# A change to a kernel

A Trainium2 kernel in Tile. Each change is traced through the code before it is run; then its result is given, and at the end why.

## The inputs

From the reference program:

~~~python
kernel_name = 'mk_sandwich_d2_jaxref_r4_773f9b'
~~~

The reference program's inputs, by name, type and shape:

~~~text
L0_attn_hidden_states: float32 [4, 512, 512]
L0_attn_in_proj_w: float32 [1024, 512]
L0_attn_gate_proj_w: float32 [1024, 512]
L0_attn_out_proj_w: float32 [512, 1024]
L0_attn_conv_weight: float32 [1024, 4]
L0_attn_conv_bias: float32 [1024]
L0_attn_dt_w: float32 [16, 64]
L0_attn_dt_b: float32 [16]
L0_attn_A_log: float32 [16, 64]
L0_attn_B: float32 [16, 64]
L0_attn_C: float32 [16, 64]
L0_attn_D: float32 [16, 64]
L0_ffn_gate_weight: float32 [8, 512]
L0_ffn_gate_up_weights: float32 [8, 704, 512]
L0_ffn_down_weights: float32 [8, 512, 352]
L0_ffn_shared_gate_up: float32 [1408, 512]
L0_ffn_shared_down: float32 [512, 704]
L1_attn_Wq: float32 [512, 2048]
L1_attn_Wk: float32 [512, 2048]
L1_attn_Wv: float32 [512, 2048]
L1_attn_Wa: float32 [512, 16]
L1_attn_ba: float32 [16]
L1_attn_Wb: float32 [512, 16]
L1_attn_bb: float32 [16]
L1_attn_Wg: float32 [512, 2048]
L1_attn_Wo: float32 [2048, 512]
L1_attn_qcw: float32 [2048, 4]
L1_attn_qcb: float32 [2048]
L1_attn_kcw: float32 [2048, 4]
L1_attn_kcb: float32 [2048]
L1_attn_vcw: float32 [2048, 4]
L1_attn_vcb: float32 [2048]
L1_attn_ln_w: float32 [128]
L1_attn_ln_b: float32 [128]
L1_ffn_switch_w: float32 [8, 262144]
L1_ffn_switch_b: float32 [8]
L1_ffn_w1: float32 [8, 32, 32]
L1_ffn_b1: float32 [8, 32]
L1_ffn_w2: float32 [8, 32, 32]
L1_ffn_b2: float32 [8, 32]
L1_ffn_w3: float32 [512, 512]
L1_ffn_b3: float32 [512]
~~~

## The kernel

This version passes the check below.

~~~python
from contextlib import ExitStack
import numpy as np
import concourse.bass as bass
import concourse.tile as tile
from concourse import mybir
from concourse._compat import with_exitstack
F32 = mybir.dt.float32
AF = mybir.ActivationFunctionType
ALU = mybir.AluOpType
AX = mybir.AxisListType
P = 128
B, S, D = 4, 512, 512
NT = B * S // P
TPB = S // P
KD = D // P
EPS = 1e-5
CI, H1 = 1024, 16
NCT = CI // P
E, F, NX = 8, 352, 10
FCH = [(0, 128), (128, 128), (256, 96)]
H2, CP = 16, P + 1
NPAIR = H2 // 2
LEVELS = [2, 4, 8, 16, 32, 64]
E2, HD = 8, 32
def _constants():
    i = np.arange(P)
    eye = np.eye(P)
    parts = {"ident": eye, "neg": -eye}
    row, col = i[:, None], i[None, :]
    parts["first"] = (col % 2 == 1) & (row == col - 1)
    parts["levels"] = np.concatenate(
        [((row // s) % 2 == 1) & (col // s == row // s - 1) for s in LEVELS], axis=1
    )
    dpad = np.zeros((P, TPB, CP))
    dpad[i, :, i + 1] = 1.0
    parts["dpad"] = dpad.reshape(P, -1)
    parts["block"] = row // HD == col // HD
    parts["ones"] = np.ones((P, P))
    parts["key"] = np.broadcast_to(E - np.arange(E), (P, E))
    pad1 = np.zeros((P, TPB, CP))
    pad1[:, :, 0] = 1.0
    parts["pad1"] = pad1.reshape(P, -1)
    at, n = {}, 0
    for name, a in parts.items():
        at[name] = (n, n + a.shape[1])
        n += a.shape[1]
    sel = np.zeros((H1, NCT, P))
    for ct in range(NCT):
        for half in range(2):
            sel[2 * ct + half, ct, half * 64 : (half + 1) * 64] = 1.0
    packed = np.concatenate([np.asarray(a, np.float32) for a in parts.values()], axis=1)
    return packed, at, sel.reshape(H1, -1).astype(np.float32)
CONST, AT, SEL = _constants()
@with_exitstack
def network(ctx: ExitStack, tc: tile.TileContext, a: dict, out: bass.AP, last: int = 4):
    nc = tc.nc
    glob = ctx.enter_context(tc.tile_pool(name="glob", bufs=1))
    small = ctx.enter_context(tc.tile_pool(name="small", bufs=4))
    psum = ctx.enter_context(tc.tile_pool(name="psum", bufs=1, space=bass.MemoryType.PSUM))
    dram = ctx.enter_context(tc.tile_pool(name="dram", bufs=2, space=bass.MemoryType.DRAM))
    def ps(tag, shape=(P, 512)):
        return psum.tile(list(shape), F32, tag=tag, name=tag, bufs={"mm": 3, "tr": 3, "sq": 2}[tag])
    x_in = a["x"].rearrange("(i p) d -> i p d", p=P)
    x = [glob.tile([P, D], F32, tag=f"x{i}", name=f"x{i}") for i in range(NT)]
    for i in range(TPB):
        nc.sync.dma_start(x[i], x_in[i])
    const = glob.tile([P, CONST.shape[1]], F32, tag="const", name="const")
    nc.scalar.dma_start(const, a["const"])
    for i in range(TPB, NT):
        nc.sync.dma_start(x[i], x_in[i])
    def c(name):
        lo, hi = AT[name]
        return const[:, lo:hi]
    ident, ones = c("ident"), c("ones")
    mhalf = glob.tile([P, 1], F32, tag="mhalf", name="mhalf")
    nc.gpsimd.memset(mhalf, -0.5)
    def stats(srcs, eps, tag):
        n = len(srcs)
        mv = small.tile([P, n, 2], F32, tag=f"mv{tag}", name="mv")
        for j, src in enumerate(srcs):
            st = small.tile([P, 6], F32, tag="st", name="st")
            nc.vector.bn_stats(st, src)
            nc.vector.bn_aggr(mv[:, j, :], st)
        rs = small.tile([P, n], F32, tag=f"rs{tag}", name="rs")
        nc.gpsimd.tensor_scalar(rs, mv[:, :, 1], eps, None, ALU.add)
        nc.gpsimd.tensor_tensor(rs, rs, mhalf.to_broadcast([P, n]), ALU.pow)
        return mv, rs
    def normalise(dst, src, mv, rs, j):
        nc.vector.tensor_scalar(
            dst, src, mv[:, j, 0:1], rs[:, j : j + 1], ALU.subtract, ALU.mult
        )
    def transposed(dst, src, i):
        tp = ps("tr")
        for k in range(KD):
            nc.tensor.transpose(tp[:, k * P : (k + 1) * P], src[:, k * P : (k + 1) * P], ident)
        nc.scalar.copy(dst[:, :, i * P : (i + 1) * P], tp.rearrange("p (k t) -> p k t", k=KD))
    def norm_transposed(pool, dst, b):
        tiles = [x[b * TPB + i] for i in range(TPB)]
        mv, rs = stats(tiles, EPS, "x")
        for i in range(TPB):
            xn = pool.tile([P, D], F32, tag="xn", name="xn", bufs=2)
            normalise(xn, tiles[i], mv, rs, i)
            transposed(dst, xn, i)
    def residual(pool, i, y):
        mv, rs = stats([y], EPS, "r")
        yn = pool.tile([P, D], F32, tag="xn", name="yn", bufs=2)
        normalise(yn, y, mv, rs, 0)
        nc.gpsimd.tensor_tensor(x[i], x[i], yn, ALU.add)
    def project(dst, w, xT, n=KD):
        for k in range(n):
            nc.tensor.matmul(dst, lhsT=w(k), rhs=xT[:, k, :], start=k == 0, stop=k == n - 1)
    def conv_silu(pool, dst, p, w, bias):
        cv = pool.tile([P, S], F32, tag="cv", name="cv", bufs=2)
        nc.scalar.activation(cv, p, AF.Identity, bias=bias, scale=w[:, 3:4])
        for j in range(1, 4):
            nc.vector.scalar_tensor_tensor(
                cv[:, j:], p[:, : S - j], w[:, 3 - j : 4 - j], cv[:, j:], ALU.mult, ALU.add
            )
        sg = pool.tile([P, S], F32, tag="sg", name="sg", bufs=2)
        nc.scalar.activation(sg, cv, AF.Sigmoid)
        nc.gpsimd.tensor_tensor(dst, cv, sg, ALU.mult)
    def top2(pool, logits, g):
        def t(tag, shape):
            return pool.tile(shape, F32, tag=tag, name=tag, bufs=1)
        def bc(v):
            return v.unsqueeze(2).to_broadcast([P, g, E])
        key = c("key").unsqueeze(1).to_broadcast([P, g, E])
        m = t("t2m", [P, g])
        nc.vector.tensor_reduce(m, logits, AX.X, ALU.max)
        e = t("t2e", [P, g, E])
        nc.vector.tensor_tensor(e, logits, bc(m), ALU.subtract)
        nc.scalar.activation(e, e, AF.Exp)
        ri = t("t2r", [P, g])
        nc.vector.tensor_reduce(ri, e, AX.X, ALU.add)
        nc.vector.reciprocal(ri, ri)
        hots, cur = [], e
        for k in range(2):
            mk = t(f"t2mk{k}", [P, g])
            nc.vector.tensor_reduce(mk, cur, AX.X, ALU.max)
            kk = t(f"t2kk{k}", [P, g, E])
            nc.vector.tensor_tensor(kk, cur, bc(mk), ALU.is_equal)
            nc.vector.tensor_tensor(kk, kk, key, ALU.mult)
            km = t(f"t2km{k}", [P, g])
            nc.vector.tensor_reduce(km, kk, AX.X, ALU.max)
            hot = t(f"t2h{k}", [P, g, E])
            nc.vector.tensor_tensor(hot, kk, bc(km), ALU.is_equal)
            hots.append(hot)
            if k == 0:
                cur = t("t2c", [P, g, E])
                nc.vector.scalar_tensor_tensor(cur, hot, -2.0, e, ALU.mult, ALU.add)
        return e, ri, hots
    def state_space():
        with tc.tile_pool(name="w1", bufs=1) as wp, tc.tile_pool(name="s1", bufs=2) as sp:
            prm = wp.tile([P, a["p1"].shape[1]], F32, tag="prm", name="prm")
            nc.scalar.dma_start(prm, a["p1"])
            sel = wp.tile([H1, NCT * P], F32, tag="sel", name="sel")
            nc.scalar.dma_start(sel, a["sel"])
            w_in = wp.tile([P, KD, CI], F32, tag="w_in", name="w_in")
            w_gate = wp.tile([P, KD, CI], F32, tag="w_gate", name="w_gate")
            w_out = wp.tile([P, NCT, D], F32, tag="w_out", name="w_out")
            for w, name in ((w_in, "w_in"), (w_gate, "w_gate")):
                src = a[name].rearrange("(k p) c -> p k c", p=P)
                for k in range(KD):
                    nc.scalar.dma_start(w[:, k, :], src[:, k, :])
            src = a["w_out"].rearrange("(k p) d -> p k d", p=P)
            for k in range(0, NCT, 2):
                nc.scalar.dma_start(w_out[:, k : k + 2, :], src[:, k : k + 2, :])
            cw = prm[:, 0:32].rearrange("p (c k) -> p c k", k=4)
            cb, al, Bc, Cc, Dc = (prm[:, 32 + 8 * j : 40 + 8 * j] for j in range(5))
            dtw = prm[:, 72:200].rearrange("p (c h) -> p c h", h=H1)
            dtb = prm[:H1, 200:201]
            A = wp.tile([P, NCT], F32, tag="A", name="A")
            nc.scalar.activation(A, al, AF.Exp)
            nc.vector.tensor_scalar(A, A, -1.0, None, ALU.mult)
            for b in range(B):
                xT = sp.tile([P, KD, S], F32, tag="xT", name="xT")
                norm_transposed(sp, xT, b)
                X = []
                for ct in range(NCT):
                    p = ps("mm")
                    project(p, lambda k: w_in[:, k, ct * P : (ct + 1) * P], xT)
                    xc = sp.tile([P, S], F32, tag="X", name="X", bufs=12)
                    conv_silu(sp, xc, p, cw[:, ct, :], cb[:, ct : ct + 1])
                    X.append(xc)
                zp = ps("sq")[:H1, :]
                for ct in range(NCT):
                    nc.tensor.matmul(
                        zp, lhsT=dtw[:, ct, :], rhs=X[ct], start=ct == 0, stop=ct == NCT - 1
                    )
                dt = softplus(sp, zp, dtb)
                G = []
                for ct in range(NCT):
                    p = ps("mm")
                    project(p, lambda k: w_gate[:, k, ct * P : (ct + 1) * P], xT)
                    g = sp.tile([P, S], F32, tag="G", name="G", bufs=10)
                    nc.scalar.activation(g, p, AF.Sigmoid)
                    G.append(g)
                for ct in range(NCT):
                    one = slice(ct, ct + 1)
                    dp = ps("tr")
                    nc.tensor.matmul(
                        dp, lhsT=sel[:, ct * P : (ct + 1) * P], rhs=dt, start=True, stop=True
                    )
                    da = sp.tile([P, S], F32, tag="da", name="da")
                    nc.scalar.activation(da, dp, AF.Exp, scale=A[:, one])
                    u = sp.tile([P, S], F32, tag="u", name="u")
                    nc.vector.scalar_tensor_tensor(u, dp, Bc[:, one], X[ct], ALU.mult, ALU.mult)
                    st = sp.tile([P, S], F32, tag="state", name="state")
                    nc.vector.tensor_tensor_scan(st, da, u, 0.0, ALU.mult, ALU.add)
                    dx = sp.tile([P, S], F32, tag="dx", name="dx")
                    nc.scalar.activation(dx, X[ct], AF.Identity, scale=Dc[:, one])
                    nc.vector.scalar_tensor_tensor(dx, st, Cc[:, one], dx, ALU.mult, ALU.add)
                    nc.gpsimd.tensor_tensor(G[ct], dx, G[ct], ALU.mult)
                for i in range(TPB):
                    po = ps("sq")
                    for ct in range(NCT):
                        nc.tensor.matmul(
                            po,
                            lhsT=G[ct][:, i * P : (i + 1) * P],
                            rhs=w_out[:, ct, :],
                            start=ct == 0,
                            stop=ct == NCT - 1,
                        )
                    residual(sp, b * TPB + i, po)
    def softplus(pool, zp, bias):
        def t(tag):
            return pool.tile([H1, S], F32, tag=tag, name=tag, bufs=1)
        z, w, s, q, r = t("sz"), t("sw"), t("ss"), t("sq_"), t("sr")
        nc.vector.tensor_scalar(z, zp, bias, None, ALU.add)
        nc.scalar.activation(w, zp, AF.Abs, bias=bias)
        nc.scalar.activation(w, w, AF.Exp, scale=-1.0)
        nc.vector.tensor_scalar(s, w, 2.0, None, ALU.add)
        nc.vector.reciprocal(s, s)
        nc.vector.tensor_tensor(s, s, w, ALU.mult)
        nc.vector.tensor_tensor(q, s, s, ALU.mult)
        nc.vector.tensor_scalar(r, q, 1.0 / 17.0, None, ALU.mult)
        for n in (15, 13, 11, 9, 7, 5, 3):
            nc.vector.scalar_tensor_tensor(r, r, 1.0 / n, q, ALU.add, ALU.mult)
        nc.vector.scalar_tensor_tensor(r, r, 1.0, s, ALU.add, ALU.mult)
        nc.vector.tensor_scalar(z, z, 0.0, 0.5, ALU.max, ALU.mult)
        nc.vector.tensor_tensor(r, r, z, ALU.add)
        dt = pool.tile([H1, S], F32, tag="dt", name="dt", bufs=2)
        nc.vector.tensor_scalar(dt, r, 2.0, None, ALU.mult)
        return dt
    def experts():
        with tc.tile_pool(name="w2", bufs=2) as wp, tc.tile_pool(name="s2", bufs=1) as sp:
            wr = sp.tile([P, KD, E], F32, tag="wr", name="wr")
            nc.scalar.dma_start(wr, a["wr"].rearrange("p (k e) -> p k e", k=KD))
            def weights(j):
                gu = wp.tile([P, KD, 2 * F], F32, tag="gu", name="gu")
                src = a["gu"][j].rearrange("(k p) f -> p k f", p=P)
                for k in range(0, KD, 2):
                    nc.sync.dma_start(gu[:, k : k + 2, :], src[:, k : k + 2, :])
                dn = wp.tile([P, len(FCH), D], F32, tag="dn", name="dn")
                for f, (lo, n) in enumerate(FCH):
                    nc.sync.dma_start(dn[:n, f, :], a["dn"][j, lo : lo + n, :])
                return gu, dn
            xT = [sp.tile([P, KD, S], F32, tag=f"xT{b}", name=f"xT{b}") for b in range(B)]
            y = [sp.tile([P, D], F32, tag=f"y{i}", name=f"y{i}") for i in range(NT)]
            for b in range(B):
                norm_transposed(sp, xT[b], b)
            lg = ps("sq")[:, : NT * E]
            for i in range(NT):
                for k in range(KD):
                    nc.tensor.matmul(
                        lg[:, i * E : (i + 1) * E],
                        lhsT=xT[i // TPB][:, k, (i % TPB) * P : (i % TPB + 1) * P],
                        rhs=wr[:, k, :],
                        start=k == 0,
                        stop=k == KD - 1,
                    )
            e, ri, hots = top2(sp, lg.rearrange("p (i e) -> p i e", e=E), NT)
            comb = sp.tile([P, NT, E], F32, tag="comb", name="comb")
            nc.vector.tensor_tensor(comb, hots[0], hots[1], ALU.add)
            nc.vector.tensor_tensor(comb, comb, e, ALU.mult)
            nc.vector.tensor_tensor(
                comb, comb, ri.unsqueeze(2).to_broadcast([P, NT, E]), ALU.mult
            )
            for j in range(NX):
                gu, dn = weights(j)
                for b in range(B):
                    act = sp.tile([P, len(FCH), S], F32, tag="act", name="act", bufs=2)
                    for f, (lo, n) in enumerate(FCH):
                        pg, pu = ps("mm"), ps("mm")
                        project(pg[:n], lambda k: gu[:, k, lo : lo + n], xT[b])
                        project(pu[:n], lambda k: gu[:, k, F + lo : F + lo + n], xT[b])
                        sl = sp.tile([P, S], F32, tag="sl", name="sl", bufs=3)
                        nc.scalar.activation(sl[:n], pg[:n], AF.Silu)
                        nc.vector.tensor_tensor(act[:n, f, :], sl[:n], pu[:n], ALU.mult)
                    for t in range(TPB):
                        i = b * TPB + t
                        pd = ps("tr")
                        for f, (lo, n) in enumerate(FCH):
                            nc.tensor.matmul(
                                pd,
                                lhsT=act[:n, f, t * P : (t + 1) * P],
                                rhs=dn[:n, f, :],
                                start=f == 0,
                                stop=f == len(FCH) - 1,
                            )
                        if j == 0:
                            nc.scalar.copy(y[i], pd)
                        elif j == 1:
                            nc.vector.tensor_tensor(y[i], y[i], pd, ALU.add)
                        else:
                            nc.vector.scalar_tensor_tensor(
                                y[i], pd, comb[:, i, j - 2 : j - 1], y[i], ALU.mult, ALU.add
                            )
                        if j == NX - 1:
                            residual(sp, i, y[i])
    def delta_rule():
        with (
            tc.tile_pool(name="w3", bufs=2) as wp,
            tc.tile_pool(name="b3", bufs=1) as bp,
            tc.tile_pool(name="s3", bufs=2) as sp,
            tc.tile_pool(name="r3", bufs=4) as rp,
        ):
            prm = bp.tile([P, a["p3"].shape[1]], F32, tag="prm3", name="prm3")
            nc.scalar.dma_start(prm, a["p3"])
            cw = prm[:, 0:192].rearrange("p (j h k) -> p j h k", j=3, k=4)
            cb = prm[:, 192:240].rearrange("p (j h) -> p j h", j=3)
            lnw, lnb = prm[:, 240:241], prm[:, 241:242]
            wab = prm[:, 242 : 242 + KD * 32].rearrange("p (k h) -> p k h", k=KD)
            ba, bb = prm[:H2, 370:371], prm[:1, 371:387]
            def chunk(v):
                return v.rearrange("p (c t) -> p c t", c=TPB)
            def one(v, cc):
                return v[:, cc * P : (cc + 1) * P]
            def every(v):
                return v.unsqueeze(1).to_broadcast([P, TPB, P])
            def decays(xT):
                zp = ps("sq")[:H2, :]
                project(zp, lambda k: wab[:, k, 0:H2], xT)
                al = bp.tile([H2, TPB, CP], F32, tag="al", name="al")
                nc.gpsimd.memset(al[:, :, 0:1], 0.0)
                nc.scalar.activation(al[:, :, 1:], chunk(zp), AF.Sigmoid, bias=ba)
                ga = bp.tile([H2, TPB * CP], F32, tag="ga", name="ga")
                flat = al.rearrange("h c t -> h (c t)")
                nc.vector.tensor_tensor_scan(ga, flat, c("pad1")[:H2], 0.0, ALU.mult, ALU.add)
                dd = dram.tile([2, H2, TPB * CP], F32, tag="dd", name="dd")
                nc.sync.dma_start(dd[0], flat)
                nc.sync.dma_start(dd[1], ga)
                bps = ps("sq")[:, : TPB * H2]
                for i in range(TPB):
                    dst = bps[:, i * H2 : (i + 1) * H2]
                    for k in range(KD):
                        nc.tensor.matmul(
                            dst,
                            lhsT=xT[:, k, i * P : (i + 1) * P],
                            rhs=wab[:, k, H2:],
                            start=k == 0,
                            stop=False,
                        )
                    nc.tensor.matmul(dst, lhsT=ones[:1, :], rhs=bb, start=False, stop=True)
                nb = bp.tile([P, TPB, H2], F32, tag="nb", name="nb", bufs=2)
                nc.scalar.activation(
                    nb, bps.rearrange("p (i h) -> p i h", h=H2), AF.Sigmoid
                )
                nc.vector.tensor_scalar(nb, nb, -1.0 / P, None, ALU.mult)
                return dd, nb
            def prepare(h, w, xT, dd, nb):
                ag = sp.tile([P, 2, TPB * CP], F32, tag="ag", name="ag")
                nc.sync.dma_start(ag, dd[:, h, :].unsqueeze(0).to_broadcast([P, 2, TPB * CP]))
                al, g = ag[:, 0, :], ag[:, 1, :].rearrange("p (c t) -> p c t", c=TPB)
                qk = sp.tile([P, 2, S], F32, tag="qk", name="qk")
                vT = rp.tile([P, S], F32, tag="vT", name="vT")
                for j, dst in ((1, qk[:, 0, :]), (0, qk[:, 1, :]), (2, vT)):
                    p = ps("mm")
                    project(p, lambda k: w[:, k, j, :], xT)
                    conv_silu(sp, dst, p, cw[:, j, h, :], cb[:, j, h : h + 1])
                kT, qT = qk[:, 0, :], qk[:, 1, :]
                d1 = sp.tile([P, TPB, CP], F32, tag="d1", name="d1", bufs=1)
                nc.gpsimd.tensor_tensor(
                    d1,
                    c("dpad").rearrange("p (c t) -> p c t", c=TPB),
                    nb[:, :, h : h + 1].to_broadcast([P, TPB, CP]),
                    ALU.mult,
                )
                m = sp.tile([P, TPB, CP], F32, tag="m", name="m")
                nc.vector.tensor_tensor_scan(
                    m.rearrange("p c t -> p (c t)"),
                    al,
                    d1.rearrange("p c t -> p (c t)"),
                    0.0,
                    ALU.mult,
                    ALU.add,
                )
                lt = sp.tile([P, TPB, P], F32, tag="lt", name="lt")
                pt = rp.tile([P, TPB, P], F32, tag="pt", name="pt")
                for dst, rhs, off in ((lt, kT, 0), (pt, qT, 1)):
                    p = ps("mm")
                    for cc in range(TPB):
                        nc.tensor.matmul(
                            one(p, cc), lhsT=one(kT, cc), rhs=one(rhs, cc), start=True, stop=True
                        )
                    nc.vector.tensor_tensor(dst, chunk(p), m[:, :, off : off + P], ALU.mult)
                kq = rp.tile([P, 2, TPB - 1, P], F32, tag="kq", name="kq")
                for j, v in enumerate((kT, qT)):
                    nc.gpsimd.tensor_tensor(
                        kq[:, j], chunk(v)[:, 1:, :], g[:, 1:, j : j + P], ALU.mult
                    )
                gc = rp.tile([P, TPB], F32, tag="gc", name="gc")
                nc.gpsimd.tensor_copy(gc, g[:, :, P])
                p = ps("tr")
                for cc in range(TPB - 1):
                    nc.tensor.transpose(one(p, cc), one(kT, cc), ident)
                kt = rp.tile([P, TPB - 1, P], F32, tag="kt", name="kt")
                nc.vector.tensor_tensor(
                    kt,
                    chunk(p)[:, : TPB - 1, :],
                    m[:, : TPB - 1, P:CP].to_broadcast([P, TPB - 1, P]),
                    ALU.mult,
                )
                yi = rp.tile([P, TPB, P], F32, tag="yi", name="yi")
                nc.gpsimd.tensor_tensor(yi, lt, every(c("first")), ALU.mult)
                nc.gpsimd.tensor_tensor(yi, yi, every(ident), ALU.add)
                return lt, yi, (vT, pt, kq, gc, kt, yi)
            def invert(both):
                def product(lhsT, rhs):
                    p = ps("tr")
                    for cc in range(TPB):
                        nc.tensor.matmul(
                            one(p, cc), lhsT=lhsT[:, cc, :], rhs=rhs[:, cc, :], start=True, stop=True
                        )
                    return chunk(p)
                for n in range(len(LEVELS)):
                    mask = every(one(c("levels"), n))
                    xs, vs = [], []
                    for lt, yi in both:
                        xi = sp.tile([P, TPB, P], F32, tag="xi", name="xi")
                        p = ps("tr")
                        for cc in range(TPB):
                            nc.tensor.transpose(one(p, cc), yi[:, cc, :], ident)
                        nc.scalar.copy(xi, chunk(p))
                        xs.append(xi)
                    for (lt, yi), xi in zip(both, xs):
                        vi = sp.tile([P, TPB, P], F32, tag="vi", name="vi")
                        nc.vector.tensor_tensor(vi, product(lt, xi), mask, ALU.mult)
                        vs.append(vi)
                    for (lt, yi), vi in zip(both, vs):
                        nc.vector.tensor_tensor(yi, yi, product(vi, yi), ALU.add)
            def recur(heads):
                o = sp.tile([P, TPB, 2, P], F32, tag="o", name="o")
                st = None
                for cc in range(TPB):
                    def pair(fill):
                        p = ps("sq")[:, : 2 * P].rearrange("p (j d) -> p j d", j=2)
                        for j in range(2):
                            terms = fill(j, *heads[j])
                            for n, (lhsT, rhs) in enumerate(terms):
                                nc.tensor.matmul(
                                    p[:, j, :],
                                    lhsT=lhsT,
                                    rhs=rhs,
                                    start=n == 0,
                                    stop=n == len(terms) - 1,
                                )
                        return p
                    def from_state(j, kq, which):
                        return [] if st is None else [(kq[:, which, cc - 1, :], st[:, j, :])]
                    r = sp.tile([P, 2, P], F32, tag="r", name="r")
                    nc.scalar.copy(
                        r,
                        pair(
                            lambda j, vT, pt, kq, gc, kt, yi: [
                                *from_state(j, kq, 0),
                                (one(vT, cc), c("neg")),
                            ]
                        ),
                    )
                    u = sp.tile([P, 2, P], F32, tag="u", name="u")
                    nc.vector.tensor_copy(
                        u, pair(lambda j, vT, pt, kq, gc, kt, yi: [(yi[:, cc, :], r[:, j, :])])
                    )
                    if cc < TPB - 1:
                        p = pair(lambda j, vT, pt, kq, gc, kt, yi: [(kt[:, cc, :], u[:, j, :])])
                        new = sp.tile([P, 2, P], F32, tag="S", name="S")
                        if st is None:
                            nc.vector.tensor_copy(new, p)
                        else:
                            for j in range(2):
                                nc.vector.scalar_tensor_tensor(
                                    new[:, j, :],
                                    st[:, j, :],
                                    heads[j][3][:, cc : cc + 1],
                                    p[:, j, :],
                                    ALU.mult,
                                    ALU.add,
                                )
                    nc.scalar.copy(
                        o[:, cc],
                        pair(
                            lambda j, vT, pt, kq, gc, kt, yi: [
                                *from_state(j, kq, 1),
                                (pt[:, cc, :], u[:, j, :]),
                            ]
                        ),
                    )
                    st = new
                return o
            def finish(o, pair, ws, wos, xT, y):
                rows = [(cc, j) for cc in range(TPB) for j in range(2)]
                mv, rs = stats([o[:, cc, j, :] for cc, j in rows], EPS / P, "o")
                for n, (cc, j) in enumerate(rows):
                    normalise(o[:, cc, j, :], o[:, cc, j, :], mv, rs, n)
                gated = []
                for j in range(2):
                    p = ps("mm")
                    project(p, lambda k: ws[j][:, k, 3, :], xT)
                    gt = sp.tile([P, S], F32, tag="gt", name="gt", bufs=1)
                    nc.scalar.activation(gt, p, AF.Sigmoid)
                    p = ps("tr")
                    for cc in range(TPB):
                        nc.tensor.transpose(one(p, cc), o[:, cc, j, :], ident)
                    oT = sp.tile([P, S], F32, tag="oT", name="oT", bufs=3)
                    nc.scalar.activation(oT, p, AF.Identity, bias=lnb, scale=lnw)
                    nc.gpsimd.tensor_tensor(oT, oT, gt, ALU.mult)
                    gated.append(oT)
                for i in range(TPB):
                    p = ps("mm")
                    for j in range(2):
                        nc.tensor.matmul(
                            p, lhsT=one(gated[j], i), rhs=wos[j], start=j == 0, stop=j == 1
                        )
                    if pair == 0:
                        nc.scalar.copy(y[i], p)
                    else:
                        nc.vector.tensor_tensor(y[i], y[i], p, ALU.add)
            for b in range(B):
                xT = bp.tile([P, KD, S], F32, tag="xT3", name="xT3")
                norm_transposed(bp, xT, b)
                dd, nb = decays(xT)
                y = [bp.tile([P, D], F32, tag=f"y3{i}", name=f"y3{i}") for i in range(TPB)]
                for pair in range(NPAIR):
                    ws, wos, heads = [], [], []
                    for j in range(2):
                        h = 2 * pair + j
                        w = wp.tile([P, KD, 4, P], F32, tag="wh", name="wh", bufs=3)
                        nc.sync.dma_start(
                            w.rearrange("p k j d -> p k (j d)"),
                            a["wh"][h].rearrange("(k p) c -> p k c", p=P),
                        )
                        wo = wp.tile([P, D], F32, tag="wo", name="wo", bufs=3)
                        nc.sync.dma_start(wo, a["wo"][h * P : (h + 1) * P, :])
                        ws.append(w)
                        wos.append(wo)
                        heads.append(prepare(h, w, xT, dd, nb))
                    invert([head[:2] for head in heads])
                    finish(recur([head[2] for head in heads]), pair, ws, wos, xT, y)
                for i in range(TPB):
                    residual(bp, b * TPB + i, y[i])
    def sequence_experts():
        with (
            tc.tile_pool(name="w4", bufs=1) as wp,
            tc.tile_pool(name="s4", bufs=2) as sp,
        ):
            w12 = wp.tile([P, 2, E2, HD], F32, tag="w12", name="w12")
            nc.scalar.dma_start(w12, a["w12"].rearrange("p (j e f) -> p j e f", j=2, e=E2))
            b12 = wp.tile([P, 2, E2], F32, tag="b12", name="b12")
            nc.scalar.dma_start(b12, a["b12"].rearrange("p (j e) -> p j e", j=2))
            w_o = wp.tile([P, KD, D], F32, tag="w4o", name="w4o")
            nc.scalar.dma_start(w_o, a["w4"].rearrange("(k p) d -> p k d", p=P))
            rows = wp.tile([1, B * E2 + D], F32, tag="rows", name="rows")
            nc.scalar.dma_start(rows, a["rows"])
            z = [wp.tile([P, TPB, D], F32, tag=f"z{b}", name=f"z{b}") for b in range(B)]
            zT = [wp.tile([P, KD, S], F32, tag=f"zT{b}", name=f"zT{b}") for b in range(B)]
            for b in range(B):
                tiles = [x[b * TPB + i] for i in range(TPB)]
                mv, rs = stats(tiles, EPS, "x")
                for i in range(TPB):
                    normalise(z[b][:, i, :], tiles[i], mv, rs, i)
                    transposed(zT[b], z[b][:, i, :], i)
            part = wp.tile([P, B, E2], F32, tag="part", name="part")
            for e in range(E2):
                sw = sp.tile([P, TPB, D], F32, tag="sw", name="sw", bufs=3)
                nc.sync.dma_start(sw, a["sw"][e].rearrange("(i p d) -> p i d", p=P, d=D))
                for b in range(B):
                    prod = sp.tile([P, TPB * D], F32, tag="prod", name="prod", bufs=1)
                    nc.vector.scalar_tensor_tensor(
                        prod,
                        z[b].rearrange("p i d -> p (i d)"),
                        1.0,
                        sw.rearrange("p i d -> p (i d)"),
                        ALU.mult,
                        ALU.mult,
                        accum_out=part[:, b, e : e + 1],
                    )
            n = B * E2
            lg = ps("sq")[:, :n]
            nc.tensor.matmul(
                lg, lhsT=ones, rhs=part.rearrange("p b e -> p (b e)"), start=True, stop=False
            )
            nc.tensor.matmul(lg, lhsT=ones[:1, :], rhs=rows[:, :n], start=False, stop=True)
            ex, ri, hots = top2(sp, lg.rearrange("p (b e) -> p b e", e=E2), B)
            hot = wp.tile([P, B, 2, E2], F32, tag="hot", name="hot")
            gate = wp.tile([P, B, 2], F32, tag="gate", name="gate")
            for k in range(2):
                nc.vector.tensor_copy(hot[:, :, k, :], hots[k])
                tmp = wp.tile([P, B, E2], F32, tag="gtmp", name="gtmp")
                nc.vector.tensor_tensor(tmp, hots[k], ex, ALU.mult)
                nc.vector.tensor_reduce(gate[:, :, k], tmp, AX.X, ALU.add)
                nc.vector.tensor_tensor(gate[:, :, k], gate[:, :, k], ri, ALU.mult)
            hot8 = hot.rearrange("p b k e -> p (b k) e")
            gate8 = gate.rearrange("p b k -> p (b k)")
            G = 2 * B
            wblk, bias = [], []
            for j in range(2):
                acc = wp.tile([P, G, HD], F32, tag=f"wacc{j}", name="wacc")
                for e in range(E2):
                    pick = hot8[:, :, e : e + 1].to_broadcast([P, G, HD])
                    src = w12[:, j, e, :].unsqueeze(1).to_broadcast([P, G, HD])
                    if e == 0:
                        nc.vector.tensor_tensor(acc, src, pick, ALU.mult)
                    else:
                        term = wp.tile([P, G, HD], F32, tag="wterm", name="wterm", bufs=2)
                        nc.gpsimd.tensor_tensor(term, src, pick, ALU.mult)
                        nc.vector.tensor_tensor(acc, acc, term, ALU.add)
                if j == 1:
                    nc.vector.tensor_tensor(
                        acc, acc, gate8.unsqueeze(2).to_broadcast([P, G, HD]), ALU.mult
                    )
                blk = wp.tile([P, G, P], F32, tag=f"wblk{j}", name="wblk")
                block = c("block").rearrange("p (n f) -> p n f", f=HD)
                for g in range(G):
                    nc.vector.tensor_tensor(
                        blk[:, g, :].rearrange("p (n f) -> p n f", f=HD),
                        block,
                        acc[:, g, :].unsqueeze(1).to_broadcast([P, P // HD, HD]),
                        ALU.mult,
                    )
                tmp = wp.tile([P, G, E2], F32, tag="btmp", name="btmp")
                nc.vector.tensor_tensor(
                    tmp, hot8, b12[:, j, :].unsqueeze(1).to_broadcast([P, G, E2]), ALU.mult
                )
                bs = wp.tile([P, G], F32, tag=f"bias{j}", name="bias")
                nc.vector.tensor_reduce(bs, tmp, AX.X, ALU.add)
                wblk.append(blk)
                bias.append(bs)
            nc.vector.tensor_tensor(bias[1], bias[1], gate8, ALU.mult)
            b2 = wp.tile([P, B], F32, tag="b2", name="b2")
            nc.vector.tensor_reduce(
                b2, bias[1].rearrange("p (b k) -> p b k", k=2), AX.X, ALU.add
            )
            for b in range(B):
                ot = sp.tile([P, KD, S], F32, tag="ot", name="ot")
                for ct in range(KD):
                    po = ps("tr")
                    for k in range(2):
                        g = 2 * b + k
                        ph = ps("mm")
                        nc.tensor.matmul(
                            ph, lhsT=wblk[0][:, g, :], rhs=zT[b][:, ct, :], start=True, stop=True
                        )
                        hh = sp.tile([P, S], F32, tag="hh", name="hh", bufs=3)
                        nc.scalar.activation(hh, ph, AF.Gelu, bias=bias[0][:, g : g + 1])
                        nc.tensor.matmul(
                            po, lhsT=wblk[1][:, g, :], rhs=hh, start=k == 0, stop=k == 1
                        )
                    nc.vector.scalar_tensor_tensor(
                        ot[:, ct, :], po, b2[:, b : b + 1], zT[b][:, ct, :], ALU.add, ALU.add
                    )
                for i in range(TPB):
                    p = ps("sq")
                    for k in range(KD):
                        nc.tensor.matmul(
                            p,
                            lhsT=ot[:, k, i * P : (i + 1) * P],
                            rhs=w_o[:, k, :],
                            start=k == 0,
                            stop=False,
                        )
                    nc.tensor.matmul(p, lhsT=ones[:1, :], rhs=rows[:, n:], start=False, stop=True)
                    residual(sp, b * TPB + i, p)
    for block in (state_space, experts, delta_rule, sequence_experts)[:last]:
        block()
    out_v = out.rearrange("(i p) d -> i p d", p=P)
    for i in range(NT):
        nc.sync.dma_start(out_v[i], x[i])
def _by_channel(v, n):
    return v.reshape(n, P, -1).transpose(1, 0, 2).reshape(P, -1)
def _arrays(t):
    f = np.float32
    p1 = np.zeros((P, 201), f)
    p1[:, 0:32] = _by_channel(t["L0_attn_conv_weight"], NCT)
    for j, name in enumerate(("conv_bias", "A_log", "B", "C", "D")):
        p1[:, 32 + 8 * j : 40 + 8 * j] = _by_channel(t[f"L0_attn_{name}"].reshape(CI), NCT)
    dtw = t["L0_attn_dt_w"].reshape(CI)
    for ct in range(NCT):
        for half in range(2):
            r = slice(half * 64, half * 64 + 64)
            p1[r, 72 + ct * H1 + 2 * ct + half] = dtw[ct * P + half * 64 :][:64]
    p1[:H1, 200] = t["L0_attn_dt_b"]
    shared = t["L0_ffn_shared_gate_up"].T
    gu = np.empty((NX, D, 2 * F), f)
    dn = np.empty((NX, F, D), f)
    for j in range(2):
        gu[j, :, :F] = shared[:, j * F : (j + 1) * F]
        gu[j, :, F:] = shared[:, 2 * F + j * F : 2 * F + (j + 1) * F]
        dn[j] = t["L0_ffn_shared_down"].T[j * F : (j + 1) * F]
    gu[2:] = t["L0_ffn_gate_up_weights"].transpose(0, 2, 1)
    dn[2:] = t["L0_ffn_down_weights"].transpose(0, 2, 1)
    p3 = np.zeros((P, 387), f)
    for j, n in enumerate("qkv"):
        p3[:, 64 * j : 64 * j + 64] = _by_channel(t[f"L1_attn_{n}cw"], H2)
        p3[:, 192 + 16 * j : 208 + 16 * j] = _by_channel(t[f"L1_attn_{n}cb"], H2)
    p3[:, 240], p3[:, 241] = t["L1_attn_ln_w"], t["L1_attn_ln_b"]
    p3[:, 242:370] = _by_channel(
        np.concatenate([t["L1_attn_Wa"], t["L1_attn_Wb"]], axis=1), KD
    )
    p3[:H2, 370] = t["L1_attn_ba"]
    p3[0, 371:387] = t["L1_attn_bb"]
    wh = np.stack([t[f"L1_attn_W{n}"].reshape(D, H2, P) for n in "qkvg"], axis=2)
    w12 = np.stack([t["L1_ffn_w1"].transpose(2, 0, 1), t["L1_ffn_w2"].transpose(2, 0, 1)], axis=1)
    b12 = np.stack([t["L1_ffn_b1"].T, t["L1_ffn_b2"].T], axis=1)
    rows = np.concatenate([np.tile(t["L1_ffn_switch_b"], B), t["L1_ffn_b3"]])[None, :]
    arrays = {
        "x": t["L0_attn_hidden_states"].reshape(B * S, D),
        "const": CONST,
        "sel": SEL,
        "p1": p1,
        "w_in": t["L0_attn_in_proj_w"].T,
        "w_gate": t["L0_attn_gate_proj_w"].T,
        "w_out": t["L0_attn_out_proj_w"].T,
        "wr": _by_channel(t["L0_ffn_gate_weight"].T, KD),
        "gu": gu,
        "dn": dn,
        "p3": p3,
        "wh": wh.transpose(1, 0, 2, 3).reshape(H2, D, 4 * P),
        "wo": t["L1_attn_Wo"],
        "sw": t["L1_ffn_switch_w"],
        "w12": np.tile(w12.reshape(HD, -1), (P // HD, 1)),
        "b12": np.tile(b12.reshape(HD, -1), (P // HD, 1)),
        "w4": t["L1_ffn_w3"].T,
        "rows": rows,
    }
    return {k: np.ascontiguousarray(v) for k, v in arrays.items()}
def kernel(last=4, **inputs):
    import concourse.bacc as bacc
    from concourse.bass_utils import run_bass_kernel_spmd
    arrays = _arrays({k: np.asarray(v) for k, v in inputs.items()})
    nc = bacc.Bacc("TRN2", target_bir_lowering=False, num_devices=1)
    aps = {
        k: nc.dram_tensor(f"in_{k}", v.shape, mybir.dt.from_np(v.dtype), kind="ExternalInput").ap()
        for k, v in arrays.items()
    }
    out = nc.dram_tensor("out", (B * S, D), F32, kind="ExternalOutput").ap()
    with tile.TileContext(nc) as tc:
        network(tc, aps, out, last)
    r = run_bass_kernel_spmd(nc, [{f"in_{k}": v for k, v in arrays.items()}], core_ids=[0])
    return r.results[0]["out"].reshape(B, S, D)
~~~

## The check

Each version is built for the chip and then run in the instruction-level simulator with its race detector on. The run must end, and the outputs must be finite and agree with the reference within bounds. A version can fail by a data race, a semaphore race, a deadlock, NaN or inf, wrong values, a read of memory that it has not written, or a refusal by the build. The simulator fills memory that was never written with NaN and refuses most reads of bytes that still belong to an earlier tile. Tile gives a tile its slot at its first write; tiles of one tag take their slots in the order in which the code first writes them, while other ready work may be reordered; a deadlock over slots is found when the kernel is built.

## Change 1, to the kernel above

~~~diff
--- before.py
+++ after.py
@@ -439,8 +439,8 @@
                         vs.append(vi)
                     for (lt, yi), vi in zip(both, vs):
                         nc.vector.tensor_tensor(yi, yi, product(vi, yi), ALU.add)
-            def recur(heads):
-                o = sp.tile([P, TPB, 2, P], F32, tag="o", name="o")
+                    yield
+            def recur(heads, o):
                 st = None
                 for cc in range(TPB):
                     def pair(fill):
@@ -497,7 +497,7 @@
                         ),
                     )
                     st = new
-                return o
+                    yield
             def finish(o, pair, ws, wos, xT, y):
                 rows = [(cc, j) for cc in range(TPB) for j in range(2)]
                 mv, rs = stats([o[:, cc, j, :] for cc, j in rows], EPS / P, "o")
@@ -526,27 +526,41 @@
                         nc.scalar.copy(y[i], p)
                     else:
                         nc.vector.tensor_tensor(y[i], y[i], p, ALU.add)
+            def in_turns(*parts):
+                parts = list(parts)
+                while parts:
+                    parts = [p for p in parts if next(p, parts) is not parts]
+            before = None
             for b in range(B):
                 xT = bp.tile([P, KD, S], F32, tag="xT3", name="xT3")
                 norm_transposed(bp, xT, b)
                 dd, nb = decays(xT)
                 y = [bp.tile([P, D], F32, tag=f"y3{i}", name=f"y3{i}") for i in range(TPB)]
-                for pair in range(NPAIR):
-                    ws, wos, heads = [], [], []
-                    for j in range(2):
-                        h = 2 * pair + j
-                        w = wp.tile([P, KD, 4, P], F32, tag="wh", name="wh", bufs=3)
-                        nc.sync.dma_start(
-                            w.rearrange("p k j d -> p k (j d)"),
-                            a["wh"][h].rearrange("(k p) c -> p k c", p=P),
-                        )
-                        wo = wp.tile([P, D], F32, tag="wo", name="wo", bufs=3)
-                        nc.sync.dma_start(wo, a["wo"][h * P : (h + 1) * P, :])
-                        ws.append(w)
-                        wos.append(wo)
-                        heads.append(prepare(h, w, xT, dd, nb))
-                    invert([head[:2] for head in heads])
-                    finish(recur([head[2] for head in heads]), pair, ws, wos, xT, y)
+                for pair in range(NPAIR + 1):
+                    now, parts = None, []
+                    if pair < NPAIR:
+                        ws, wos, heads = [], [], []
+                        for j in range(2):
+                            h = 2 * pair + j
+                            w = wp.tile([P, KD, 4, P], F32, tag="wh", name="wh", bufs=3)
+                            nc.sync.dma_start(
+                                w.rearrange("p k j d -> p k (j d)"),
+                                a["wh"][h].rearrange("(k p) c -> p k c", p=P),
+                            )
+                            wo = wp.tile([P, D], F32, tag="wo", name="wo", bufs=3)
+                            nc.sync.dma_start(wo, a["wo"][h * P : (h + 1) * P, :])
+                            ws.append(w)
+                            wos.append(wo)
+                            heads.append(prepare(h, w, xT, dd, nb))
+                        now = ([head[2] for head in heads], pair, ws, wos, xT, y)
+                        parts.append(invert([head[:2] for head in heads]))
+                    if before:
+                        o = sp.tile([P, TPB, 2, P], F32, tag="o", name="o")
+                        parts.append(recur(before[0], o))
+                    in_turns(*parts)
+                    if before:
+                        finish(o, *before[1:])
+                    before = now
                 for i in range(TPB):
                     residual(bp, b * TPB + i, y[i])
     def sequence_experts():
~~~

### Trace

1. The diff, hunk by hunk.
- `invert`: a `yield` after each of the six levels makes it a generator. Tags `xi`, `vi` and PSUM tag `tr` are unchanged.
- `recur(heads, o)`: the `o` tile is now allocated by the caller.
- `recur` end: `yield` after `st = new` replaces `return o`. Tags `r`, `u`, `S` and PSUM tag `sq` are unchanged.
- New `in_turns` and `before = None`.
- Pair loop: `range(NPAIR + 1)`, nine trips. Each trip prepares pair p, interleaves `invert` of pair p with `recur` of pair p-1, and then runs `finish` of pair p-1. Tags `wh` and `wo` keep `bufs=3`; the `r3` pool keeps `bufs=4`.

2. Does `in_turns` run every generator to its end? `parts = [p for p in parts if next(p, parts) is not parts]` uses the old list as the exhaustion sentinel, because the name is rebound only after the comprehension ends. Each `yield` gives None, which is not the list, so the part stays. `invert` gives six yields and `recur` four; the seventh and fifth calls return the sentinel and drop them. On trip 0 only `invert` runs; on trip 8 only `recur`. All the instructions are traced.

3. Does a generator see names that have moved by the time it resumes? `both` and `heads` are arguments, so they are fixed per generator. The lambdas in `recur` capture `cc`, `r`, `u` and `st`, but `pair(...)` calls them at once, inside the same turn. On cc=3 `new` keeps its older value and `st = new` has no later reader. `ws, wos, heads` are new lists on each trip, and the tuple `now` holds the old ones. This closes.

4. Is `o` written before `finish` reads it? `o = sp.tile(...)` precedes `recur(before[0], o)`; four turns write `o[:, cc]` for cc=0..3 with `nc.scalar.copy`. `in_turns` returns only after that, and `finish(o, *before[1:])` then normalises the eight rows. The argument order matches: `before[1:]` is pair, ws, wos, xT, y. No byte of `o` is unwritten.

5. The per-head tiles in `r3`: `vT`, `pt`, `kq`, `gc`, `kt`, `yi`, four slots each. At trip 1, heads 0 and 1 still await `recur`, while heads 2 and 3 are prepared: four live tiles per tag, four slots. At trip 2, heads 4 and 5 take the slots of heads 0 and 1, whose last readers were traced at trip 1 in `recur`. The count fits exactly.

6. The `lt` tag in `s3`, two slots: heads 2p and 2p+1 are last read by `invert` of the same trip, which ends before the next `prepare`. `qk` and `ag` are read only inside `prepare`. `xT3` and the `y3` tiles have one slot, and trip 8 drains the last pair of each batch before the next `xT3` is written; `before = now` leaves None there. These close.

7. The weight tiles: `w = wp.tile([P, KD, 4, P], F32, tag="wh", name="wh", bufs=3)`. Their readers are `project(p, lambda k: w[:, k, j, :], xT)` in `prepare` for j = 1, 0, 2, and `project(p, lambda k: ws[j][:, k, 3, :], xT)` in `finish`. So a head's `wh` tile lives until the gate projection of its own pair. Run by hand with b=0:
- Trip 0: head 0 to slot 0, head 1 to slot 1. `before` is None, so no `finish` runs. Both stay live.
- Trip 1: head 2 to slot 2. Head 3 needs a fourth tile; it must wait for head 0 to be released.
- Head 0's last reader is the gate projection of `finish` for pair 0, traced at the end of trip 1.
Before the change, `finish` of pair 0 was traced ahead of head 2's load, so two tiles were held and the third slot served prefetch.

8. Can the waiting DMA simply be overtaken by `finish` of pair 0, since other ready work may be reordered? Its data chain does not need head 3: `recur` of pair 0 reads the heads 0 and 1 tiles, and `stats` and `normalise` read `o`. But its gate projection writes `p = ps("mm")`. Tiles of one tag are first written in code order, and `prepare` of head 3 writes `mm` tiles earlier in the code: three for k, q, v and two for `lt` and `pt`. The first of these is written by `project` from `w` of head 3, which has not been loaded. So:
- head 3's `wh` DMA waits for the release of head 0's tile;
- that release waits for the gate matmuls of `finish` for pair 0;
- those matmuls write an `mm` tile that comes after head 3's `mm` tiles in tag order;
- head 3's first `mm` tile waits for head 3's `wh` DMA.
The three `mm` slots do not help, since the order of first writes is what binds. The cycle is closed.

9. Does anything release head 0 otherwise? Only slice j=3 is outstanding, but a release depends on all accessors of the tile, and one DMA loads all four slices. Nothing copies that slice away. The cycle stands on every schedule.

10. `wo`, also three slots: head 3's `wo` waits for head 0's, read by the last matmuls of `finish` for pair 0. `prepare` does not read `wo`, so this alone makes no cycle through `mm`; it is a second wait on the same `finish`.

11. PSUM and operands: `invert` uses `tr` and `recur` uses `sq`; the banks are distinct by tag, and no new operand form or tile size appears. The pool sums do not grow, so space refuses nothing.

12. Weighing: the Python control flow, the `o` tile and the `r3` counts close. The `wh` tag with four live tiles in three slots closes a cycle through the `mm` order at trip 1 of the first batch, independently of timing. It should be met while the kernel is built, before any value or race can be checked. The forecast is a deadlock over slots.

Verdict before the run: it deadlocks (chance of passing: 4 in 100).

### Result

The version deadlocked.

~~~text
DeadlockException: Deadlock detected!
Tile wh_5354 (needed by I-5355, InstDMACopy from kernel.py::546) is waiting for a slot of tag 'wh' (without tag= or offset=, a tile's tag is its name) of pool 'w3' (bufs=3); all of that tag's slots are held by wh_4877, wh_4956, wh_5275.
Tile wo_5356 (needed by I-5357, InstDMACopy from kernel.py::551) is waiting for a slot of tag 'wo' (without tag= or offset=, a tile's tag is its name) of pool 'w3' (bufs=3); all of that tag's slots are held by wo_4879, wo_4958, wo_5277.
Tile al_14157 (needed by I-14158, InstMemset from kernel.py::335) is waiting for a slot of tag 'al' (without tag= or offset=, a tile's tag is its name) of pool 'b3' (bufs=1); all of that tag's slots are held by al_9499.
Tile ag_5924 (needed by I-5925, InstDMACopy from kernel.py::363) is waiting for a slot of tag 'ag' (without tag= or offset=, a tile's tag is its name) of pool 's3' (bufs=2); all of that tag's slots are held by ag_5358, ag_5845.
Tile d1_6454 (needed by I-6455, InstTensorTensor from kernel.py::373) is waiting for a slot of tag 'd1' (without tag= or offset=, a tile's tag is its name) of pool 's3' (bufs=1); all of that tag's slots are held by d1_5967.
If the tiles on a line above must be live at the same time, raise bufs= for their tag or give some of them another tag.
  line 761, in kernel: with tile.TileContext(nc) as tc:
~~~

## Trying a fix

Steps 7 to 9 found this fault: wh_5354 is head 3's tile, and wh_4877, wh_4956 and wh_5275 are those of heads 0, 1 and 2. The gate slice needs its own tile, so that `prepare` alone holds `wh`; four whole tiles would cost 8192 bytes more per partition.

~~~diff
--- before.py
+++ after.py
@@ -507,5 +507,5 @@
                 for j in range(2):
                     p = ps("mm")
-                    project(p, lambda k: ws[j][:, k, 3, :], xT)
+                    project(p, lambda k: ws[j][:, k, :], xT)
                     gt = sp.tile([P, S], F32, tag="gt", name="gt", bufs=1)
                     nc.scalar.activation(gt, p, AF.Sigmoid)
@@ -543,12 +543,14 @@
                         for j in range(2):
                             h = 2 * pair + j
-                            w = wp.tile([P, KD, 4, P], F32, tag="wh", name="wh", bufs=3)
+                            w = wp.tile([P, KD, 3, P], F32, tag="wh", name="wh", bufs=3)
+                            src = a["wh"][h].rearrange("(k p) c -> p k c", p=P)
                             nc.sync.dma_start(
-                                w.rearrange("p k j d -> p k (j d)"),
-                                a["wh"][h].rearrange("(k p) c -> p k c", p=P),
+                                w.rearrange("p k j d -> p k (j d)"), src[:, :, : 3 * P]
                             )
+                            wg = wp.tile([P, KD, P], F32, tag="wg", name="wg", bufs=3)
+                            nc.sync.dma_start(wg, src[:, :, 3 * P :])
                             wo = wp.tile([P, D], F32, tag="wo", name="wo", bufs=3)
                             nc.sync.dma_start(wo, a["wo"][h * P : (h + 1) * P, :])
-                            ws.append(w)
+                            ws.append(wg)
                             wos.append(wo)
                             heads.append(prepare(h, w, xT, dd, nb))
~~~

Head 3's `wh` now waits only for head 0's q, k and v projections, so its `mm` tiles can be written. `wg` and `wo` of head 3 still wait for `finish` of pair 0, but `prepare` reads neither, so no cycle forms. Three slots of 6144 plus three of 2048 bytes equal the old 24576. The remaining risk is a second fault in the interleaving, such as a slot order or race, that the deadlock hid. Chance of passing: 88 in 100.

The patched version passed the check.

The run confirms that `wg` and `wo` with three slots each close no cycle and that nothing behind the deadlock fails the check; the patched version was not run on a chip. The patch cures the fault and keeps the interleaving. It gives up a single load per head, and head 3's `wg` still waits for `finish` of pair 0. A fourth `wg` slot, 2048 bytes per partition, would remove that wait.

## Why change 1 failed

The deciding rule is the one given with the check: tiles of one tag are first written in the order of the code. The message supplies the slot holders but not the link through `mm`, which is read from the code. The starting kernel was protected because `finish` of a pair was traced ahead of the next pair's loads, so its gate projections came earlier in the `mm` order.

On a chip. The build stops while the instructions are being ordered, so no program exists and nothing reaches a chip.

The trace in hindsight. Step 8 decided it, resting on step 7's count of four live `wh` tiles in three slots. Recounted: 3 + 2 = 5 `mm` tiles per `prepare`; six yields in `invert` and four in `recur`; four live tiles for four `r3` slots. The result lists step 10's second wait, and the patched version, which leaves `wo` at three slots and passes, bears out that this wait alone makes no cycle. It keeps the generators, `o` and the `r3` pool, so its pass supports steps 2 to 5 in the simulator. Whether raising `wh` alone would suffice was not run.

To carry over. When a loop is software-pipelined so that the last stage of one trip moves behind the first stage of the next, recount the live tiles of every tag that last stage still reads, weights included. Where they exceed `bufs`, check whether the reads that free a slot wait, by data or by the order of first writes within a tag, for work that needs the waiting tile. Here `wh` does so and `wo` does not.
